# A change to a kernel

A Trainium2 kernel in raw Bass. Each change is traced through the code before it is run; then its result is given, and at the end why.

## The inputs

The reference program's inputs, by name, type and shape:

~~~text
x: float32 [16, 112, 256]
ctx_512: float32 [16, 375, 128]
L0_xattn_Wq: float32 [256, 256]
L0_xattn_bq: float32 [256]
L0_xattn_Wk: float32 [128, 256]
L0_xattn_bk: float32 [256]
L0_xattn_Wv: float32 [128, 256]
L0_xattn_bv: float32 [256]
L0_ffn_weight: float8_e4m3fn [256, 256]
L0_ffn_weight_scale: float32 []
L0_ffn_bias: float32 [256]
~~~

## The kernel

This version passes the check below.

~~~python
import concourse.bass as bass
from concourse import mybir
from contextlib import ExitStack
B, Q, DX = 16, 112, 256
K, DC = 375, 128
KP, KJ = 125, 3
PAIRS = B // 2
XC = DX // 128
FP8_MAX = 448.0
EPS = 1e-5
AMAX_FLOOR = 1e-12
CENTRE = -float(DX)
PAST = 2
XB_AT = ((0, 1), (2,), (3, 4), (5,), (6,), (7,)) + ((),) * 8
GROUPS = (range(0, 1), range(1, 2), range(2, 3), range(3, 4), range(4, 6), range(6, PAIRS))
def pairs_in(g):
    return slice(GROUPS[g].start, GROUPS[g].stop)
X_WHOLE = range(2, PAIRS - 1)
def x_landed(g):
    return 16 * sum(2 if n in X_WHOLE else 1 for n in GROUPS[g])
def groups_with(p):
    return sum(1 for pairs in GROUPS if pairs.start <= p.n)
class Pair:
    def __init__(self, half, k):
        self.half, self.k = half, k
    def back(self, pairs):
        return Pair(self.half, self.k - pairs)
    @property
    def n(self):
        return 2 * self.half + self.k
    @property
    def side(self):
        return self.k % 2
    @property
    def turn(self):
        return self.half + self.k // 2
    def exists(self):
        return not isinstance(self.half, int) or 0 <= self.n < PAIRS
def count(p, per=1, h=None, before=0):
    return 2 * per * p.half + (per * (p.k + PAST) + (per if h is None else h + 1) - before)
def xattn_ffn_kernel(nc, x, ctx, ctx_t, wq_t, wk_t, wv, bq, bv, w_t, w_scale, bias, out):
    fp32, bf16 = mybir.dt.float32, mybir.dt.bfloat16
    u8, u16, u32 = mybir.dt.uint8, mybir.dt.uint16, mybir.dt.uint32
    ALU, ACT, AX = mybir.AluOpType, mybir.ActivationFunctionType, mybir.AxisListType
    stack = ExitStack()
    with stack:
        def sb(name, shape, dt=fp32):
            return stack.enter_context(nc.sbuf_tensor(name, shape, dt))
        def ps(name, shape, dt=fp32):
            return stack.enter_context(nc.psum_tensor(name, shape, dt))
        def sem(name):
            return stack.enter_context(nc.semaphore(name))
        ident = sb("ident", [128, 128])
        ident_b = sb("ident_b", [128, 128], bf16)
        warm = sb("warm", [128, 512], bf16)
        wq_ts = sb("wq_ts", [128, XC, DX])
        wk_ts = sb("wk_ts", [128, XC, DC])
        bq_s = sb("bq_s", [128, XC])
        wqk = sb("wqk", [128, XC, DC])
        bqk = sb("bqk", [128, 1])
        wv_s = sb("wv_s", [128, DX])
        bv_b = sb("bv_b", [Q, DX])
        bias_b = sb("bias_b", [Q, DX])
        ws_s = sb("ws_s", [Q, 1])
        ws_neg = sb("ws_neg", [Q, 1])
        eps_s = sb("eps_s", [Q, 1])
        w8 = sb("w8", [128, XC, DX], u8)
        w_bits = sb("w_bits", [128, XC, DX], u16)
        w_mag = sb("w_mag", [128, XC, DX], u16)
        w_sign = sb("w_sign", [128, XC, DX], u16)
        w_sub = sb("w_sub", [128, XC, DX], bf16)
        w_abs = sb("w_abs", [128, XC, DX], bf16)
        w_b = sb("w_b", [128, XC, DX], bf16)
        x_s = sb("x_s", [128, PAIRS, 2, DX])
        ctx_s = sb("ctx_s", [128, PAIRS, 2, KJ, DC])
        ctx_ts = sb("ctx_ts", [DC, PAIRS, 2, K])
        stats_1 = sb("stats_1", [Q, PAIRS, 2, 6])
        moments_1 = sb("moments_1", [Q, PAIRS, 2, 2])
        log_var_1 = sb("log_var_1", [Q, PAIRS, 2])
        rstd_1 = sb("rstd_1", [Q, PAIRS, 2])
        neg_mean_1 = sb("neg_mean_1", [Q, PAIRS, 2])
        def two(name, shape, dt=fp32):
            return [sb(f"{name}_{i}", shape, dt) for i in range(2)]
        xn = two("xn", [Q, 2, DX])
        xn_t = two("xn_t", [128, XC, 2 * Q])
        tq_t = two("tq_t", [DC, 2, Q])
        xb = sb("xb", [Q, PAIRS, 2, DX])
        x1 = two("x1", [Q, 2, DX])
        x1b = two("x1b", [Q, 2, DX])
        sum_2 = two("sum_2", [Q, 2])
        xc = two("xc", [Q, 2, DX])
        square_sum = two("square_sum", [Q, 2])
        log_var_2 = two("log_var_2", [Q, 2])
        rstd_2 = two("rstd_2", [Q, 2])
        abs_max = two("abs_max", [Q, 2])
        q_step = two("q_step", [Q, 2])
        q_scale = two("q_scale", [Q, 2])
        out_scale = two("out_scale", [Q, 2])
        magnitude = two("magnitude", [Q, 2, DX], bf16)
        magic = two("magic", [Q, 2, DX], bf16)
        shifted = two("shifted", [Q, 2, DX])
        quant = two("quant", [Q, 2, DX], bf16)
        quant_t = two("quant_t", [128, XC, 2, Q], bf16)
        out_s = two("out_s", [Q, 2, DX])
        neg_max = sb("neg_max", [Q, 4])
        row_sum = sb("row_sum", [Q, 4])
        row_inv = sb("row_inv", [Q, 4])
        probs = two("probs", [Q, K])
        probs_t = two("probs_t", [KP, KJ, Q])
        pc_t = two("pc_t", [DC, Q])
        squares = sb("squares", [Q, DX])
        ps_x = ps("ps_x", [128, 512])
        ps_s = [ps(f"ps_s{i}", [128, 512]) for i in range(2)]
        ps_p = ps("ps_p", [128, 512])
        ps_o = [ps(f"ps_o{i}", [128, 512]) for i in range(2)]
        ps_q = ps("ps_q", [128, 1024], bf16)
        ps_f = ps("ps_f", [128, 512])
        wqk_in, bq_in, wv_in, w8_in = sem("wqk_in"), sem("bq_in"), sem("wv_in"), sem("w8_in")
        bv_in, bias_in, ws_in = sem("bv_in"), sem("bias_in"), sem("ws_in")
        x_in = [sem(f"x_in{i}") for i in range(len(GROUPS))]
        stats_ready, moments_ready = sem("stats_ready"), sem("moments_ready")
        neg_mean_1_ready = sem("neg_mean_1_ready")
        log_var_1_ready, rstd_1_ready = sem("log_var_1_ready"), sem("rstd_1_ready")
        ctx_in = [sem(f"ctx_in{i}") for i in range(PAIRS)]
        ctx_t_in = [sem(f"ctx_t_in{i}") for i in range(PAIRS)]
        stored = [sem(f"stored{i}") for i in range(2)]
        ident_set, ident_ready, wqk_made, wqk_ready = sem("ident_set"), sem("ident_ready"), sem("wqk_made"), sem("wqk_ready")
        eps_ready, ws_ready, w_step = sem("eps_ready"), sem("ws_ready"), sem("w_step")
        warm_set, second_quant_ready, first_xn_ready = sem("warm_set"), sem("second_quant_ready"), sem("first_xn_ready")
        counted = {"dve": [], "act": [], "pool": [], "pe": []}
        def counting(engine, name, per=1):
            counted[engine].append((sem(name), per))
            return counted[engine][-1][0]
        def start_counts(engine, name):
            for s, per in counted[name]:
                engine.sem_inc(s, PAST * per)
        pc_ready = counting("dve", "pc_ready", 2)
        max_ready = counting("dve", "max_ready", 2)
        inv_ready = counting("dve", "inv_ready")
        x1_ready = counting("dve", "x1_ready", 2)
        abs_max_ready = counting("dve", "abs_max_ready")
        q_step_ready = counting("dve", "q_step_ready")
        q_scale_ready = counting("dve", "q_scale_ready")
        out_scale_ready = counting("dve", "out_scale_ready")
        magic_ready = counting("dve", "magic_ready")
        shifted_ready = counting("dve", "shifted_ready", 2)
        out_ready = counting("dve", "out_ready", 2)
        xt_ready = counting("act", "xt_ready")
        tq_ready = counting("act", "tq_ready")
        probs_ready = counting("act", "probs_ready", 2)
        probs_t_ready = counting("act", "probs_t_ready", 2)
        square_sum_ready = counting("act", "square_sum_ready", 2)
        log_var_2_ready = counting("act", "log_var_2_ready")
        rstd_2_ready = counting("act", "rstd_2_ready")
        magnitude_ready = counting("act", "magnitude_ready", 2)
        quant_t_ready = counting("act", "quant_t_ready")
        xn_ready = counting("pool", "xn_ready")
        xb_ready = counting("pool", "xb_ready")
        xc_ready = counting("pool", "xc_ready", 2)
        x1b_ready = counting("pool", "x1b_ready")
        quant_ready = counting("pool", "quant_ready")
        xt_made = counting("pe", "xt_made")
        tq_made = counting("pe", "tq_made")
        scores_made = counting("pe", "scores_made", 2)
        probs_t_made = counting("pe", "probs_t_made", 2)
        pc_made = counting("pe", "pc_made", 2)
        attn_made = counting("pe", "attn_made", 2)
        quant_t_made = counting("pe", "quant_t_made")
        linear_made = counting("pe", "linear_made")
        ctx_rows = ctx.rearrange("(n h) (p j) d -> n p h j d", h=2, j=KJ)
        ctx_flat = ctx.rearrange("b k d -> (b k) d")
        ctx_cols = ctx_t.rearrange("(n h) d k -> n d h k", h=2)
        x_flat = x.rearrange("b q d -> (b q) d")
        x_all = x.rearrange("(n h) q d -> q n h d", h=2)
        out_rows = out.rearrange("(n h) q d -> n q h d", h=2)
        KP0 = 112
        LAST_LAG = 5
        def pipeline(engine, steps):
            for u in range(PAIRS + LAST_LAG):
                steps(Pair(0, u))
        def in_step(u, n):
            return isinstance(u.half, int) and u.n == n
        def is_last(p):
            return isinstance(p.half, int) and p.n == PAIRS - 1
        def run(stage, p, *h):
            if p.exists():
                stage(p, *h)
        block = stack.enter_context(nc.Block())
        @block.sync
        def _(sp):
            def load_x(g):
                for n in GROUPS[g]:
                    if n not in X_WHOLE:
                        sp.dma_start(x_s[0:Q, n], x_all[:, n]).then_inc(x_in[g], 16)
                    else:
                        for h in range(2):
                            first = (2 * n + h) * Q
                            sp.dma_start(x_s[:, n, h], x_flat[first:first + 128]).then_inc(x_in[g], 16)
            def load_ctx_t(n):
                sp.dma_start(ctx_ts[:, n], ctx_cols[n]).then_inc(ctx_t_in[n], 16)
            def load_ctx(n):
                if n < PAIRS - 1:
                    for h in range(2):
                        first = (2 * n + h) * K
                        sp.dma_start(ctx_s[:, n, h], ctx_flat[first:first + 128 * KJ].rearrange("(p j) d -> p j d", j=KJ))\
                            .then_inc(ctx_in[n], 16)
                    return
                sp.dma_start(ctx_s[0:KP0, n], ctx_rows[n, 0:KP0]).then_inc(ctx_in[n], 16)
                sp.dma_start(ctx_s[KP0:KP, n], ctx_rows[n, KP0:KP]).then_inc(ctx_in[n], 16)
            def store(p):
                sp.wait_ge(out_ready, count(p, 2))
                sp.dma_start(out_rows[p.n], out_s[p.side][:]).then_inc(stored[p.side], 16)
            load_x(0)
            sp.dma_start(wk_ts[:], wk_t.rearrange("(c p) n -> p c n", p=128)).then_inc(wqk_in, 16)
            sp.dma_start(wq_ts[:], wq_t.rearrange("(c p) n -> p c n", p=128)).then_inc(wqk_in, 16)
            sp.dma_start(bq_s[:], bq).then_inc(bq_in, 16)
            load_x(1)
            load_ctx_t(0)
            load_x(2)
            sp.dma_start(bv_b[:], bv.rearrange("(a n) -> a n", a=1).broadcast_to([Q, DX])).then_inc(bv_in, 16)
            load_ctx(0)
            load_x(3)
            sp.dma_start(wv_s[:], wv).then_inc(wv_in, 16)
            sp.dma_start(w8[:], w_t.rearrange("(c p) n -> p c n", p=128)).then_inc(w8_in, 16)
            load_ctx_t(1)
            load_ctx(1)
            load_x(4)
            load_ctx_t(2)
            load_ctx(2)
            load_x(5)
            sp.dma_start(bias_b[:], bias.rearrange("(a n) -> a n", a=1).broadcast_to([Q, DX])).then_inc(bias_in, 16)
            sp.dma_start(ws_s[:], w_scale.broadcast_to([Q, 1])).then_inc(ws_in, 16)
            for n in range(3, PAIRS):
                load_ctx_t(n)
                load_ctx(n)
            for n in range(PAIRS):
                store(Pair(0, n))
            for i in range(2):
                sp.wait_ge(stored[i], 16 * (1 + PAIRS // 2))
        @block.gpsimd
        def _(pool):
            def normalise_1(p):
                pool.wait_ge(neg_mean_1_ready, groups_with(p))
                pool.wait_ge(rstd_1_ready, groups_with(p))
                pool.wait_ge(xt_made, count(p.back(2)))
                for h in range(1 if p.n == 0 else 2):
                    last = pool.tensor_scalar(xn[p.side][:, h], x_s[0:Q, p.n, h], neg_mean_1[:, p.n, h:h + 1],
                                              rstd_1[:, p.n, h:h + 1], ALU.add, ALU.mult)
                last.then_inc(xn_ready, 1)
            def add_bv(p):
                pool.wait_ge(bv_in, 16)
                pool.wait_ge(x_in[groups_with(p) - 1], x_landed(groups_with(p) - 1))
                pool.tensor_tensor(xb[:, p.n], x_s[0:Q, p.n], bv_b[:].unsqueeze(1).broadcast_to([Q, 2, DX]),
                                   ALU.add).then_inc(xb_ready, 1)
            def centre_2(p, h):
                pool.wait_ge(x1_ready, count(p, 2, h))
                pool.wait_ge(square_sum_ready, count(p.back(2), 2))
                pool.wait_ge(shifted_ready, count(p.back(2), 2))
                pool.tensor_scalar(xc[p.side][:, h], x1[p.side][:, h], CENTRE, sum_2[p.side][:, h:h + 1],
                                   ALU.mult, ALU.add).then_inc(xc_ready, 1)
            def add_bias(p):
                pool.wait_ge(bias_in, 16)
                pool.wait_ge(x1_ready, count(p, 2))
                pool.wait_ge(out_ready, count(p.back(2), 2))
                pool.tensor_tensor(x1b[p.side][:], x1[p.side][:], bias_b[:].unsqueeze(1).broadcast_to([Q, 2, DX]),
                                   ALU.add).then_inc(x1b_ready, 1)
            def unshift(p):
                batches = 1 if is_last(p) else 2
                pool.wait_ge(shifted_ready, count(p, 2, batches - 1))
                pool.wait_ge(quant_t_made, count(p.back(2)))
                pool.tensor_tensor(quant[p.side][:, 0:batches], shifted[p.side][:, 0:batches],
                                   magic[p.side][:, 0:batches], ALU.subtract).then_inc(quant_ready, 1)
            def steps(u):
                run(centre_2, u.back(4), 0)
                run(centre_2, u.back(4), 1)
                run(unshift, u.back(5))
                run(add_bias, u.back(5))
                run(normalise_1, u)
                for n in XB_AT[u.n]:
                    add_bv(Pair(0, n))
            start_counts(pool, "pool")
            for m in (ident, ident_b):
                pool.memset(m[:], 0.0).then_inc(ident_set, 1)
            for n, m in enumerate((ident, ident_b)):
                pool.wait_ge(ident_set, n + 1)
                pool.affine_select(out=m[:], in_=m[:], compare_op=ALU.not_equal, fill=1.0, base=0,
                                   pattern=[[-1, 128]], channel_multiplier=1).then_inc(ident_ready, 1)
            pipeline(pool, steps)
        @block.scalar
        def _(act):
            def take_rstd_1(g):
                act.wait_ge(moments_ready, g + 1)
                act.activation(log_var_1[:, pairs_in(g)], moments_1[:, pairs_in(g), :, 1], ACT.Ln,
                               bias=eps_s[:, 0:1]).then_inc(log_var_1_ready, 1)
                act.wait_ge(log_var_1_ready, g + 1)
                act.activation(rstd_1[:, pairs_in(g)], log_var_1[:, pairs_in(g)], ACT.Exp,
                               scale=-0.5).then_inc(rstd_1_ready, 1)
            def evict_wqk():
                act.wait_ge(wqk_made, 1)
                act.activation(wqk[:], ps_s[0][:, 0:XC * DC], ACT.Copy).then_inc(wqk_ready, 1)
            def evict_bqk():
                act.wait_ge(wqk_made, 2)
                act.activation(bqk[:], ps_s[1][:, 0:1], ACT.Copy).then_inc(wqk_ready, 1)
            def evict_xt(p):
                act.wait_ge(xt_made, count(p))
                act.wait_ge(tq_made, count(p.back(2)))
                act.activation(xn_t[p.side][:], ps_x[:, 0:XC * 2 * Q], ACT.Copy).then_inc(xt_ready, 1)
            def evict_tq(p):
                act.wait_ge(tq_made, count(p))
                act.wait_ge(wqk_ready, 2)
                act.wait_ge(scores_made, count(p.back(2), 2))
                act.activation(tq_t[p.side][:], ps_x[:, 0:2 * Q], ACT.Identity, bias=bqk[:, 0:1]).then_inc(tq_ready, 1)
            def exp(p, h):
                slot = 2 * p.side + h
                act.wait_ge(max_ready, count(p, 2, h))
                act.wait_ge(probs_t_made, count(p.back(1), 2, h))
                act.activation(probs[h][:], ps_s[h][0:Q, 0:K], ACT.Exp, bias=neg_max[:, slot:slot + 1],
                               accum_out=row_sum[:, slot:slot + 1]).then_inc(probs_ready, 1)
            def evict_probs_t(p, h):
                act.wait_ge(probs_t_made, count(p, 2, h))
                act.wait_ge(pc_made, count(p.back(1), 2, h))
                act.activation(probs_t[h][:], ps_p[0:KP, 0:KJ * Q], ACT.Copy).then_inc(probs_t_ready, 1)
            def sum_squares(p, h):
                act.wait_ge(xc_ready, count(p, 2, h))
                act.wait_ge(square_sum_ready, count(p, 2, h, before=1))
                act.activation(squares[:], xc[p.side][:, h], ACT.Square,
                               accum_out=square_sum[p.side][:, h:h + 1]).then_inc(square_sum_ready, 1)
            def take_log_2(p):
                act.wait_ge(square_sum_ready, count(p, 2))
                act.activation(log_var_2[p.side][:], square_sum[p.side][:], ACT.Ln, bias=eps_s[:, 0:1],
                               scale=1.0 / (DX * CENTRE * CENTRE)).then_inc(log_var_2_ready, 1)
            def take_rstd_2(p):
                act.wait_ge(log_var_2_ready, count(p))
                act.wait_ge(out_scale_ready, count(p.back(2)))
                act.activation(rstd_2[p.side][:], log_var_2[p.side][:], ACT.Exp, scale=-0.5).then_inc(rstd_2_ready, 1)
            def take_magnitude(p, h):
                act.wait_ge(q_scale_ready, count(p))
                act.wait_ge(magic_ready, count(p.back(2)))
                act.activation(magnitude[p.side][:, h], xc[p.side][:, h], ACT.Abs,
                               scale=q_scale[p.side][:, h:h + 1]).then_inc(magnitude_ready, 1)
            def evict_quant_t(p):
                act.wait_ge(quant_t_made, count(p))
                act.wait_ge(linear_made, count(p.back(2)))
                act.activation(quant_t[p.side][:], ps_q[:, 0:XC * 2 * Q], ACT.Copy).then_inc(quant_t_ready, 1)
            def steps(u):
                if in_step(u, 0):
                    take_rstd_1(0)
                    evict_wqk()
                run(exp, u.back(1), 0)
                run(take_log_2, u.back(3))
                run(take_rstd_2, u.back(4))
                run(evict_xt, u)
                if in_step(u, 0):
                    evict_bqk()
                    take_rstd_1(1)
                run(evict_probs_t, u.back(1), 0)
                run(exp, u.back(1), 1)
                run(evict_quant_t, u.back(4))
                run(evict_tq, u)
                if in_step(u, 0):
                    take_rstd_1(2)
                if in_step(u, 1):
                    take_rstd_1(3)
                if in_step(u, 3):
                    take_rstd_1(4)
                if in_step(u, 4):
                    take_rstd_1(5)
                run(sum_squares, u.back(2), 0)
                run(sum_squares, u.back(2), 1)
                run(evict_probs_t, u.back(1), 1)
                run(take_magnitude, u.back(2), 0)
                run(take_magnitude, u.back(2), 1)
            act.preload_act_table_set("natural_log_exp_and_others")
            start_counts(act, "act")
            act.wait_ge(eps_ready, 1)
            pipeline(act, steps)
        @block.vector
        def _(dve):
            def take_moments_1(g):
                dve.wait_ge(x_in[g], x_landed(g))
                for n in GROUPS[g]:
                    for h in range(2):
                        last = dve.bn_stats(stats_1[:, n, h], x_s[0:Q, n, h])
                last.then_inc(stats_ready, 1)
                dve.wait_ge(stats_ready, g + 1)
                for n in GROUPS[g]:
                    for h in range(2):
                        last = dve.bn_aggr(moments_1[:, n, h], stats_1[:, n, h])
                last.then_inc(moments_ready, 1)
                dve.wait_ge(moments_ready, g + 1)
                dve.tensor_scalar(neg_mean_1[:, pairs_in(g)], moments_1[:, pairs_in(g), :, 0], -1.0, None,
                                  ALU.mult).then_inc(neg_mean_1_ready, 1)
            def normalise_first_second():
                dve.wait_ge(neg_mean_1_ready, 1)
                dve.wait_ge(rstd_1_ready, 1)
                dve.tensor_scalar(xn[0][:, 1], x_s[0:Q, 0, 1], neg_mean_1[:, 0, 1:2], rstd_1[:, 0, 1:2],
                                  ALU.add, ALU.mult).then_inc(first_xn_ready, 1)
            def evict_pc(p, h):
                dve.wait_ge(pc_made, count(p, 2, h))
                dve.wait_ge(attn_made, count(p.back(1), 2, h))
                dve.tensor_copy(pc_t[h][:], ps_o[h][:, 0:Q]).then_inc(pc_ready, 1)
            def row_max(p, h):
                slot = 2 * p.side + h
                dve.wait_ge(scores_made, count(p, 2, h))
                dve.tensor_reduce(neg_max[:, slot:slot + 1], ps_s[h][0:Q, 0:K], AX.X, ALU.max,
                                  negate=True).then_inc(max_ready, 1)
            def invert_sums(p):
                at = slice(2 * p.side, 2 * p.side + 2)
                dve.wait_ge(probs_ready, count(p, 2))
                dve.reciprocal(row_inv[:, at], row_sum[:, at]).then_inc(inv_ready, 1)
            def residual_1(p, h):
                slot = 2 * p.side + h
                dve.wait_ge(attn_made, count(p, 2, h))
                dve.wait_ge(inv_ready, count(p))
                dve.wait_ge(xb_ready, count(p))
                dve.wait_ge(xc_ready, count(p.back(2), 2))
                dve.wait_ge(x1b_ready, count(p.back(2)))
                dve.scalar_tensor_tensor(x1[p.side][:, h], ps_o[h][0:Q, DC:DC + DX], row_inv[:, slot:slot + 1],
                                         xb[:, p.n, h], ALU.mult, ALU.add,
                                         accum_out=sum_2[p.side][:, h:h + 1]).then_inc(x1_ready, 1)
            def take_abs_max(p):
                dve.wait_ge(xc_ready, count(p, 2))
                dve.tensor_reduce(abs_max[p.side][:], xc[p.side][:], AX.X, ALU.max,
                                  apply_absolute_value=True).then_inc(abs_max_ready, 1)
            def take_q_step(p):
                dve.wait_ge(abs_max_ready, count(p))
                dve.tensor_scalar(q_step[p.side][:], abs_max[p.side][:], -CENTRE * AMAX_FLOOR * EPS ** 0.5,
                                  1.0 / FP8_MAX, ALU.max, ALU.mult).then_inc(q_step_ready, 1)
            def take_q_scale(p):
                dve.wait_ge(q_step_ready, count(p))
                dve.wait_ge(magnitude_ready, count(p.back(2), 2))
                dve.reciprocal(q_scale[p.side][:], q_step[p.side][:]).then_inc(q_scale_ready, 1)
            def take_out_scale(p):
                dve.wait_ge(rstd_2_ready, count(p))
                dve.scalar_tensor_tensor(out_scale[p.side][:], q_step[p.side][:], ws_neg[:, 0:1], rstd_2[p.side][:],
                                         ALU.mult, ALU.mult).then_inc(out_scale_ready, 1)
            def take_magic(p):
                dve.wait_ge(magnitude_ready, count(p, 2))
                dve.wait_ge(quant_ready, count(p.back(2)))
                dve.tensor_scalar(magic[p.side][:], magnitude[p.side][:], 1.5 * 2.0 ** -6, 2.0 ** 20,
                                  ALU.max, ALU.mult).then_inc(magic_ready, 1)
            def shift(p, h):
                dve.wait_ge(magic_ready, count(p))
                dve.scalar_tensor_tensor(shifted[p.side][:, h], xc[p.side][:, h], q_scale[p.side][:, h:h + 1],
                                         magic[p.side][:, h], ALU.mult, ALU.add).then_inc(shifted_ready, 1)
            def unshift_second(p):
                dve.wait_ge(shifted_ready, count(p, 2))
                dve.wait_ge(quant_t_made, count(p.back(2)))
                dve.tensor_tensor(quant[p.side][:, 1], shifted[p.side][:, 1], magic[p.side][:, 1],
                                  ALU.subtract).then_inc(second_quant_ready, 1)
            def residual_2(p, h):
                dve.wait_ge(linear_made, count(p))
                dve.wait_ge(x1b_ready, count(p))
                dve.wait_ge(out_scale_ready, count(p))
                dve.wait_ge(stored[p.side], 16 * (p.turn + 1))
                dve.scalar_tensor_tensor(out_s[p.side][:, h], ps_f[0:Q, h * DX:(h + 1) * DX],
                                         out_scale[p.side][:, h:h + 1], x1b[p.side][:, h],
                                         ALU.mult, ALU.add).then_inc(out_ready, 1)
            def after_step(i):
                dve.wait_ge(w_step, i)
            def decode_weights():
                dve.wait_ge(w8_in, 16)
                dve.tensor_copy(w_bits[:], w8[:]).then_inc(w_step, 1)
                after_step(1)
                dve.tensor_scalar(w_mag[:], w_bits[:], 0x7F, 4, ALU.bitwise_and, ALU.logical_shift_left).then_inc(w_step, 1)
                dve.tensor_scalar(w_sign[:], w_bits[:], 0x80, 8, ALU.bitwise_and, ALU.logical_shift_left).then_inc(w_step, 1)
                after_step(2)
                dve.tensor_scalar(w_sub[:], w_mag[:], 7.0 * 2 ** 4, 2.0 ** -13, ALU.min, ALU.mult).then_inc(w_step, 1)
            def finish_weights():
                after_step(4)
                dve.scalar_tensor_tensor(w_abs[:], w_mag[:].bitcast(bf16), 2.0 ** 120, w_sub[:],
                                         ALU.mult, ALU.max).then_inc(w_step, 1)
                after_step(5)
                dve.tensor_tensor(w_b[:].bitcast(u16), w_abs[:].bitcast(u16), w_sign[:],
                                  ALU.bitwise_or).then_inc(w_step, 1)
            def scale_weight_scale():
                dve.wait_ge(ws_in, 16)
                dve.tensor_scalar(ws_neg[:], ws_s[:], 1.0 / CENTRE, None, ALU.mult).then_inc(ws_ready, 1)
                dve.wait_ge(ws_ready, 1)
            def steps(u):
                if in_step(u, 0):
                    take_moments_1(0)
                    normalise_first_second()
                    take_moments_1(1)
                    take_moments_1(2)
                run(residual_2, u.back(4), 0)
                run(row_max, u, 0)
                run(row_max, u, 1)
                if in_step(u, 0):
                    take_moments_1(3)
                run(residual_2, u.back(4), 1)
                run(take_magic, u.back(2))
                run(evict_pc, u.back(1), 1)
                run(residual_1, u.back(1), 0)
                run(shift, u.back(2), 0)
                run(residual_1, u.back(1), 1)
                run(shift, u.back(2), 1)
                if is_last(u.back(2)):
                    unshift_second(u.back(2))
                run(invert_sums, u)
                if in_step(u, 1):
                    decode_weights()
                    finish_weights()
                if in_step(u, 2):
                    scale_weight_scale()
                    take_moments_1(4)
                if in_step(u, 3):
                    take_moments_1(5)
                run(take_out_scale, u.back(3))
                run(take_abs_max, u.back(1))
                run(evict_pc, u, 0)
                run(take_q_step, u.back(1))
                run(take_q_scale, u.back(1))
            dve.memset(warm[:], 0.0).then_inc(warm_set, 1)
            start_counts(dve, "dve")
            for i in range(2):
                dve.sem_inc(stored[i], 16)
            dve.memset(eps_s[:], EPS).then_inc(eps_ready, 1)
            pipeline(dve, steps)
        @block.tensor
        def _(pe):
            def keep_warm(products):
                for _ in range(products):
                    pe.matmul(ps_f[:], warm[:, 0:128], warm[:], start=True, stop=True)
            def transpose_x(p):
                pe.wait_ge(xn_ready, count(p))
                if p.n == 0:
                    pe.wait_ge(first_xn_ready, 1)
                pe.wait_ge(tq_ready, count(p.back(1)))
                for c in range(XC):
                    for h in range(2):
                        at = (2 * c + h) * Q
                        last = pe.transpose(ps_x[:, at:at + Q], xn[p.side][:, h, 128 * c:128 * (c + 1)], ident[0:Q, 0:Q])
                last.then_inc(xt_made, 1)
            def project(p):
                pe.wait_ge(wqk_ready, 1)
                pe.wait_ge(xt_ready, count(p))
                for c in range(XC):
                    last = pe.matmul(ps_x[:, 0:2 * Q], wqk[:, c], xn_t[p.side][:, c], start=c == 0, stop=c == XC - 1)
                last.then_inc(tq_made, 1)
            def score(p, h):
                pe.wait_ge(tq_ready, count(p))
                pe.wait_ge(ctx_t_in[p.n], 16)
                pe.wait_ge(probs_ready, count(p.back(1), 2, h))
                pe.matmul(ps_s[h][0:Q, 0:K], tq_t[p.side][:, h], ctx_ts[:, p.n, h], start=True, stop=True)\
                    .then_inc(scores_made, 1)
            def transpose_probs(p, h):
                pe.wait_ge(probs_ready, count(p, 2, h))
                pe.wait_ge(probs_t_ready, count(p, 2, h, before=1))
                for j in range(KJ):
                    last = pe.transpose(ps_p[0:KP, j * Q:(j + 1) * Q], probs[h][:, j * KP:(j + 1) * KP], ident[0:Q, 0:Q])
                last.then_inc(probs_t_made, 1)
            def attend(p, h):
                pe.wait_ge(probs_t_ready, count(p, 2, h))
                pe.wait_ge(ctx_in[p.n], 32)
                pe.wait_ge(x1_ready, count(p.back(1), 2, h))
                for j in range(KJ):
                    last = pe.matmul(ps_o[h][:, 0:Q], ctx_s[0:KP, p.n, h, j], probs_t[h][:, j], start=j == 0, stop=j == KJ - 1)
                last.then_inc(pc_made, 1)
            def value(p, h):
                pe.wait_ge(wv_in, 16)
                pe.wait_ge(pc_ready, count(p, 2, h))
                pe.matmul(ps_o[h][0:Q, DC:DC + DX], pc_t[h][:], wv_s[:], start=True, stop=True).then_inc(attn_made, 1)
            def transpose_quant(p):
                pe.wait_ge(quant_ready, count(p))
                if is_last(p):
                    pe.wait_ge(second_quant_ready, 1)
                pe.wait_ge(quant_t_ready, count(p.back(1)))
                for c in range(XC):
                    for h in range(2):
                        at = (2 * c + h) * Q
                        last = pe.transpose(ps_q[:, at:at + Q], quant[p.side][:, h, 128 * c:128 * (c + 1)], ident_b[0:Q, 0:Q])
                last.then_inc(quant_t_made, 1)
            def linear(p):
                pe.wait_ge(w_step, 6)
                pe.wait_ge(quant_t_ready, count(p))
                pe.wait_ge(out_ready, count(p.back(1), 2))
                for h in range(2):
                    for c in range(XC):
                        last = pe.matmul(ps_f[0:Q, h * DX:(h + 1) * DX], quant_t[p.side][:, c, h], w_b[:, c],
                                         start=c == 0, stop=c == XC - 1)
                last.then_inc(linear_made, 1)
            def steps(u):
                run(score, u.back(1), 0)
                run(score, u.back(1), 1)
                run(transpose_x, u)
                if in_step(u, 0):
                    make_bqk()
                    keep_warm(2)
                run(attend, u.back(2), 1)
                run(value, u.back(2), 0)
                run(transpose_quant, u.back(4))
                run(transpose_probs, u.back(1), 0)
                run(value, u.back(2), 1)
                run(project, u)
                if in_step(u, 0):
                    keep_warm(1)
                run(attend, u.back(1), 0)
                run(transpose_probs, u.back(1), 1)
                run(linear, u.back(4))
            def make_bqk():
                pe.wait_ge(bq_in, 16)
                for e in range(XC):
                    last = pe.matmul(ps_s[1][:, 0:1], wk_ts[:, e], bq_s[:, e:e + 1], start=e == 0, stop=e == XC - 1)
                last.then_inc(wqk_made, 1)
            start_counts(pe, "pe")
            pe.wait_ge(warm_set, 1)
            keep_warm(7)
            pe.wait_ge(wqk_in, 32)
            for i in range(XC):
                for e in range(XC):
                    last = pe.matmul(ps_s[0][:, i * DC:(i + 1) * DC], wq_ts[:, e, 128 * i:128 * (i + 1)], wk_ts[:, e],
                                     start=e == 0, stop=e == XC - 1)
            last.then_inc(wqk_made, 1)
            pe.wait_ge(ident_ready, 2)
            pipeline(pe, steps)
def kernel(x, ctx_512, L0_xattn_Wq, L0_xattn_bq, L0_xattn_Wk, L0_xattn_bk, L0_xattn_Wv, L0_xattn_bv,
           L0_ffn_weight, L0_ffn_weight_scale, L0_ffn_bias):
    import numpy as np
    import concourse.bacc as bacc
    from concourse.bass_utils import run_bass_kernel_spmd
    ctx = np.asarray(ctx_512)
    arrays = {
        "x": np.asarray(x),
        "ctx": ctx,
        "ctx_t": ctx.reshape(B, KP, KJ, DC).transpose(0, 3, 2, 1).reshape(B, DC, K),
        "wq_t": np.asarray(L0_xattn_Wq).T,
        "wk_t": np.asarray(L0_xattn_Wk).T,
        "wv": np.asarray(L0_xattn_Wv),
        "bq": np.asarray(L0_xattn_bq).reshape(XC, 128).T,
        "bv": np.asarray(L0_xattn_bv),
        "w_t": np.asarray(L0_ffn_weight).T.view(np.uint8),
        "w_scale": np.asarray(L0_ffn_weight_scale).reshape(1, 1),
        "bias": np.asarray(L0_ffn_bias),
    }
    arrays = {f"in_{k}": np.ascontiguousarray(v) for k, v in arrays.items()}
    nc = bacc.Bacc("TRN2", target_bir_lowering=False, num_devices=1)
    args = [nc.dram_tensor(k, v.shape, mybir.dt.from_np(v.dtype), kind="ExternalInput").ap() for k, v in arrays.items()]
    args.append(nc.dram_tensor("out_0", (B, Q, DX), mybir.dt.float32, kind="ExternalOutput").ap())
    xattn_ffn_kernel(nc, *args)
    return run_bass_kernel_spmd(nc, [arrays], core_ids=[0]).results[0]["out_0"]
~~~

## The check

Each version is built for the chip and then run in the instruction-level simulator with its race detector on. The run must end, and the outputs must be finite and agree with the reference within bounds. A version can fail by a data race, a semaphore race, a deadlock, NaN or inf, wrong values, a read of memory that it has not written, or a refusal by the build. The simulator fills memory that was never written with NaN and refuses most reads of bytes that still belong to an earlier tile. The race detector takes semaphore waits and drains, with what follows from them, as order. Queue order serves between TensorE's matmuls and transposes, except in the row-tile case below; on another engine it does not order a compute instruction's write after an earlier compute instruction's read, whatever the distance. It also counts as data races, when nothing orders them, two engines on one PSUM bank and 32-partition quadrant, reads included; two matmuls from different row tiles of one tiling mode into one bank and quadrant; and two Pool instructions in which different Q7 cores both read or both write the same 16 partitions, the cores being counted from each operand's start partition. A wait on an engine's compute instruction covers its earlier compute instructions. Most reads of SBUF or PSUM bytes last written under another tensor's name are refused, padding included.

## Change 1, to the kernel above

~~~diff
--- before.py
+++ after.py
@@ -87,6 +87,7 @@
         xb = sb("xb", [Q, PAIRS, 2, DX])
         x1 = two("x1", [Q, 2, DX])
         x1b = two("x1b", [Q, 2, DX])
+        last_x1b = sb("last_x1b", [Q, 2, DX])
         sum_2 = two("sum_2", [Q, 2])
         xc = two("xc", [Q, 2, DX])
         square_sum = two("square_sum", [Q, 2])
@@ -126,7 +127,12 @@
         stored = [sem(f"stored{i}") for i in range(2)]
         ident_set, ident_ready, wqk_made, wqk_ready = sem("ident_set"), sem("ident_ready"), sem("wqk_made"), sem("wqk_ready")
         eps_ready, ws_ready, w_step = sem("eps_ready"), sem("ws_ready"), sem("w_step")
-        warm_set, second_quant_ready, first_xn_ready = sem("warm_set"), sem("second_quant_ready"), sem("first_xn_ready")
+        warm_set, first_xn_ready = sem("warm_set"), sem("first_xn_ready")
+        last_abs_max_ready, last_q_step_ready, last_q_scale_ready = sem("last_abs_max_ready"), sem("last_q_step_ready"), sem("last_q_scale_ready")
+        last_magnitude_ready, last_magic_ready, last_shifted_ready = sem("last_magnitude_ready"), sem("last_magic_ready"), sem("last_shifted_ready")
+        last_quant_ready, last_quant_t_made, last_quant_t_ready = sem("last_quant_ready"), sem("last_quant_t_made"), sem("last_quant_t_ready")
+        last_linear_made, last_out_ready, last_stored = sem("last_linear_made"), sem("last_out_ready"), sem("last_stored")
+        last_x1b_ready = sem("last_x1b_ready")
         counted = {"dve": [], "act": [], "pool": [], "pe": []}
         def counting(engine, name, per=1):
             counted[engine].append((sem(name), per))
@@ -174,14 +180,12 @@
         x_all = x.rearrange("(n h) q d -> q n h d", h=2)
         out_rows = out.rearrange("(n h) q d -> n q h d", h=2)
         KP0 = 112
-        LAST_LAG = 5
-        def pipeline(engine, steps):
-            for u in range(PAIRS + LAST_LAG):
+        LAST = Pair(0, PAIRS - 1)
+        def pipeline(turns, steps):
+            for u in range(turns):
                 steps(Pair(0, u))
         def in_step(u, n):
             return isinstance(u.half, int) and u.n == n
-        def is_last(p):
-            return isinstance(p.half, int) and p.n == PAIRS - 1
         def run(stage, p, *h):
             if p.exists():
                 stage(p, *h)
@@ -233,10 +237,14 @@
             for n in range(3, PAIRS):
                 load_ctx_t(n)
                 load_ctx(n)
-            for n in range(PAIRS):
+            for n in range(PAIRS - 1):
                 store(Pair(0, n))
-            for i in range(2):
-                sp.wait_ge(stored[i], 16 * (1 + PAIRS // 2))
+            for h in range(2):
+                sp.wait_ge(last_out_ready, h + 1)
+                sp.dma_start(out_rows[LAST.n][:, h], out_s[LAST.side][:, h]).then_inc(last_stored, 16)
+            sp.wait_ge(stored[0], 16 * (1 + PAIRS // 2))
+            sp.wait_ge(stored[1], 16 * (PAIRS // 2))
+            sp.wait_ge(last_stored, 32)
         @block.gpsimd
         def _(pool):
             def normalise_1(p):
@@ -265,11 +273,14 @@
                 pool.tensor_tensor(x1b[p.side][:], x1[p.side][:], bias_b[:].unsqueeze(1).broadcast_to([Q, 2, DX]),
                                    ALU.add).then_inc(x1b_ready, 1)
             def unshift(p):
-                batches = 1 if is_last(p) else 2
-                pool.wait_ge(shifted_ready, count(p, 2, batches - 1))
+                pool.wait_ge(shifted_ready, count(p, 2))
                 pool.wait_ge(quant_t_made, count(p.back(2)))
-                pool.tensor_tensor(quant[p.side][:, 0:batches], shifted[p.side][:, 0:batches],
-                                   magic[p.side][:, 0:batches], ALU.subtract).then_inc(quant_ready, 1)
+                pool.tensor_tensor(quant[p.side][:], shifted[p.side][:], magic[p.side][:],
+                                   ALU.subtract).then_inc(quant_ready, 1)
+            def add_bias_to_last():
+                pool.wait_ge(x1_ready, count(LAST, 2))
+                pool.tensor_tensor(last_x1b[:], x1[LAST.side][:], bias_b[:].unsqueeze(1).broadcast_to([Q, 2, DX]),
+                                   ALU.add).then_inc(last_x1b_ready, 1)
             def steps(u):
                 run(centre_2, u.back(4), 0)
                 run(centre_2, u.back(4), 1)
@@ -285,7 +296,16 @@
                 pool.wait_ge(ident_set, n + 1)
                 pool.affine_select(out=m[:], in_=m[:], compare_op=ALU.not_equal, fill=1.0, base=0,
                                    pattern=[[-1, 128]], channel_multiplier=1).then_inc(ident_ready, 1)
-            pipeline(pool, steps)
+            pipeline(PAIRS + 2, steps)
+            centre_2(LAST.back(1), 0)
+            centre_2(LAST.back(1), 1)
+            unshift(LAST.back(2))
+            add_bias(LAST.back(2))
+            centre_2(LAST, 0)
+            centre_2(LAST, 1)
+            unshift(LAST.back(1))
+            add_bias(LAST.back(1))
+            add_bias_to_last()
         @block.scalar
         def _(act):
             def take_rstd_1(g):
@@ -370,10 +390,45 @@
                 run(evict_probs_t, u.back(1), 1)
                 run(take_magnitude, u.back(2), 0)
                 run(take_magnitude, u.back(2), 1)
+            def take_last_magnitude(h):
+                act.wait_ge(last_q_scale_ready, h + 1)
+                act.wait_ge(magic_ready, count(LAST.back(2)))
+                act.activation(magnitude[LAST.side][:, h], xc[LAST.side][:, h], ACT.Abs,
+                               scale=q_scale[LAST.side][:, h:h + 1]).then_inc(last_magnitude_ready, 1)
+            def evict_last_quant_t(h):
+                act.wait_ge(last_quant_t_made, h + 1)
+                act.wait_ge(linear_made, count(LAST.back(2)))
+                act.activation(quant_t[LAST.side][:, :, h],
+                               ps_q[:, 0:XC * 2 * Q].rearrange("p (c h q) -> p c h q", c=XC, h=2)[:, :, h],
+                               ACT.Copy).then_inc(last_quant_t_ready, 1)
             act.preload_act_table_set("natural_log_exp_and_others")
             start_counts(act, "act")
             act.wait_ge(eps_ready, 1)
-            pipeline(act, steps)
+            pipeline(PAIRS, steps)
+            take_rstd_2(LAST.back(3))
+            exp(LAST, 0)
+            exp(LAST, 1)
+            evict_probs_t(LAST, 0)
+            evict_quant_t(LAST.back(3))
+            evict_probs_t(LAST, 1)
+            take_log_2(LAST.back(2))
+            take_rstd_2(LAST.back(2))
+            sum_squares(LAST.back(1), 0)
+            sum_squares(LAST.back(1), 1)
+            take_magnitude(LAST.back(1), 0)
+            take_magnitude(LAST.back(1), 1)
+            evict_quant_t(LAST.back(2))
+            take_log_2(LAST.back(1))
+            take_rstd_2(LAST.back(1))
+            sum_squares(LAST, 0)
+            take_last_magnitude(0)
+            take_last_magnitude(1)
+            sum_squares(LAST, 1)
+            take_log_2(LAST)
+            take_rstd_2(LAST)
+            evict_quant_t(LAST.back(1))
+            evict_last_quant_t(0)
+            evict_last_quant_t(1)
         @block.vector
         def _(dve):
             def take_moments_1(g):
@@ -443,11 +498,42 @@
                 dve.wait_ge(magic_ready, count(p))
                 dve.scalar_tensor_tensor(shifted[p.side][:, h], xc[p.side][:, h], q_scale[p.side][:, h:h + 1],
                                          magic[p.side][:, h], ALU.mult, ALU.add).then_inc(shifted_ready, 1)
-            def unshift_second(p):
-                dve.wait_ge(shifted_ready, count(p, 2))
-                dve.wait_ge(quant_t_made, count(p.back(2)))
-                dve.tensor_tensor(quant[p.side][:, 1], shifted[p.side][:, 1], magic[p.side][:, 1],
-                                  ALU.subtract).then_inc(second_quant_ready, 1)
+            def take_last_abs_max(h):
+                dve.wait_ge(xc_ready, count(LAST, 2, h))
+                dve.tensor_reduce(abs_max[LAST.side][:, h:h + 1], xc[LAST.side][:, h], AX.X, ALU.max,
+                                  apply_absolute_value=True).then_inc(last_abs_max_ready, 1)
+            def take_last_scales(h):
+                dve.wait_ge(last_abs_max_ready, h + 1)
+                dve.tensor_scalar(q_step[LAST.side][:, h:h + 1], abs_max[LAST.side][:, h:h + 1],
+                                  -CENTRE * AMAX_FLOOR * EPS ** 0.5, 1.0 / FP8_MAX,
+                                  ALU.max, ALU.mult).then_inc(last_q_step_ready, 1)
+                dve.wait_ge(last_q_step_ready, h + 1)
+                dve.wait_ge(magnitude_ready, count(LAST.back(2), 2))
+                dve.reciprocal(q_scale[LAST.side][:, h:h + 1], q_step[LAST.side][:, h:h + 1]).then_inc(last_q_scale_ready, 1)
+            def quantise_last(h):
+                dve.wait_ge(last_magnitude_ready, h + 1)
+                dve.wait_ge(quant_ready, count(LAST.back(2)))
+                dve.tensor_scalar(magic[LAST.side][:, h], magnitude[LAST.side][:, h], 1.5 * 2.0 ** -6, 2.0 ** 20,
+                                  ALU.max, ALU.mult).then_inc(last_magic_ready, 1)
+                dve.wait_ge(last_magic_ready, h + 1)
+                dve.scalar_tensor_tensor(shifted[LAST.side][:, h], xc[LAST.side][:, h], q_scale[LAST.side][:, h:h + 1],
+                                         magic[LAST.side][:, h], ALU.mult, ALU.add).then_inc(last_shifted_ready, 1)
+                dve.wait_ge(last_shifted_ready, h + 1)
+                dve.wait_ge(quant_t_made, count(LAST.back(2)))
+                dve.tensor_tensor(quant[LAST.side][:, h], shifted[LAST.side][:, h], magic[LAST.side][:, h],
+                                  ALU.subtract).then_inc(last_quant_ready, 1)
+            def take_last_out_scale():
+                dve.wait_ge(last_q_step_ready, 2)
+                dve.wait_ge(rstd_2_ready, count(LAST))
+                dve.scalar_tensor_tensor(out_scale[LAST.side][:], q_step[LAST.side][:], ws_neg[:, 0:1], rstd_2[LAST.side][:],
+                                         ALU.mult, ALU.mult).then_inc(out_scale_ready, 1)
+            def residual_2_last(h):
+                dve.wait_ge(last_linear_made, h + 1)
+                dve.wait_ge(last_x1b_ready, 1)
+                dve.wait_ge(out_scale_ready, count(LAST))
+                dve.wait_ge(stored[LAST.side], 16 * (LAST.turn + 1))
+                dve.scalar_tensor_tensor(out_s[LAST.side][:, h], ps_s[h][0:Q, 0:DX], out_scale[LAST.side][:, h:h + 1],
+                                         last_x1b[:, h], ALU.mult, ALU.add).then_inc(last_out_ready, 1)
             def residual_2(p, h):
                 dve.wait_ge(linear_made, count(p))
                 dve.wait_ge(x1b_ready, count(p))
@@ -495,8 +581,6 @@
                 run(shift, u.back(2), 0)
                 run(residual_1, u.back(1), 1)
                 run(shift, u.back(2), 1)
-                if is_last(u.back(2)):
-                    unshift_second(u.back(2))
                 run(invert_sums, u)
                 if in_step(u, 1):
                     decode_weights()
@@ -516,7 +600,46 @@
             for i in range(2):
                 dve.sem_inc(stored[i], 16)
             dve.memset(eps_s[:], EPS).then_inc(eps_ready, 1)
-            pipeline(dve, steps)
+            pipeline(PAIRS - 1, steps)
+            residual_2(LAST.back(4), 0)
+            row_max(LAST, 0)
+            row_max(LAST, 1)
+            residual_2(LAST.back(4), 1)
+            evict_pc(LAST.back(1), 1)
+            residual_1(LAST.back(1), 0)
+            take_magic(LAST.back(2))
+            residual_1(LAST.back(1), 1)
+            shift(LAST.back(2), 0)
+            shift(LAST.back(2), 1)
+            invert_sums(LAST)
+            evict_pc(LAST, 0)
+            take_out_scale(LAST.back(3))
+            take_abs_max(LAST.back(1))
+            take_q_step(LAST.back(1))
+            take_q_scale(LAST.back(1))
+            residual_2(LAST.back(3), 0)
+            evict_pc(LAST, 1)
+            residual_1(LAST, 0)
+            residual_2(LAST.back(3), 1)
+            residual_1(LAST, 1)
+            take_magic(LAST.back(1))
+            shift(LAST.back(1), 0)
+            take_out_scale(LAST.back(2))
+            take_last_abs_max(0)
+            take_last_scales(0)
+            shift(LAST.back(1), 1)
+            take_last_abs_max(1)
+            take_last_scales(1)
+            residual_2(LAST.back(2), 0)
+            quantise_last(0)
+            residual_2(LAST.back(2), 1)
+            quantise_last(1)
+            take_out_scale(LAST.back(1))
+            residual_2(LAST.back(1), 0)
+            residual_2(LAST.back(1), 1)
+            take_last_out_scale()
+            residual_2_last(0)
+            residual_2_last(1)
         @block.tensor
         def _(pe):
             def keep_warm(products):
@@ -563,8 +686,6 @@
                 pe.matmul(ps_o[h][0:Q, DC:DC + DX], pc_t[h][:], wv_s[:], start=True, stop=True).then_inc(attn_made, 1)
             def transpose_quant(p):
                 pe.wait_ge(quant_ready, count(p))
-                if is_last(p):
-                    pe.wait_ge(second_quant_ready, 1)
                 pe.wait_ge(quant_t_ready, count(p.back(1)))
                 for c in range(XC):
                     for h in range(2):
@@ -598,6 +719,19 @@
                 run(attend, u.back(1), 0)
                 run(transpose_probs, u.back(1), 1)
                 run(linear, u.back(4))
+            def transpose_last_quant(h):
+                pe.wait_ge(last_quant_ready, h + 1)
+                pe.wait_ge(quant_t_ready, count(LAST.back(1)))
+                for c in range(XC):
+                    at = (2 * c + h) * Q
+                    last = pe.transpose(ps_q[:, at:at + Q], quant[LAST.side][:, h, 128 * c:128 * (c + 1)], ident_b[0:Q, 0:Q])
+                last.then_inc(last_quant_t_made, 1)
+            def last_linear(h):
+                pe.wait_ge(last_quant_t_ready, h + 1)
+                pe.wait_ge(probs_ready, count(LAST, 2, h))
+                for c in range(XC):
+                    last = pe.matmul(ps_s[h][0:Q, 0:DX], quant_t[LAST.side][:, c, h], w_b[:, c], start=c == 0, stop=c == XC - 1)
+                last.then_inc(last_linear_made, 1)
             def make_bqk():
                 pe.wait_ge(bq_in, 16)
                 for e in range(XC):
@@ -613,7 +747,28 @@
                                      start=e == 0, stop=e == XC - 1)
             last.then_inc(wqk_made, 1)
             pe.wait_ge(ident_ready, 2)
-            pipeline(pe, steps)
+            pipeline(PAIRS, steps)
+            score(LAST, 0)
+            score(LAST, 1)
+            attend(LAST.back(1), 1)
+            value(LAST.back(1), 0)
+            transpose_probs(LAST, 0)
+            value(LAST.back(1), 1)
+            transpose_quant(LAST.back(3))
+            transpose_probs(LAST, 1)
+            attend(LAST, 0)
+            linear(LAST.back(3))
+            attend(LAST, 1)
+            value(LAST, 0)
+            value(LAST, 1)
+            transpose_quant(LAST.back(2))
+            linear(LAST.back(2))
+            transpose_quant(LAST.back(1))
+            linear(LAST.back(1))
+            transpose_last_quant(0)
+            transpose_last_quant(1)
+            last_linear(0)
+            last_linear(1)
 def kernel(x, ctx_512, L0_xattn_Wq, L0_xattn_bq, L0_xattn_Wk, L0_xattn_bk, L0_xattn_Wv, L0_xattn_bv,
            L0_ffn_weight, L0_ffn_weight_scale, L0_ffn_bias):
     import numpy as np
~~~

### Trace

1. Diff, in order.
- SBUF: new `last_x1b` [Q, 2, DX].
- Semaphores: `second_quant_ready` goes, thirteen `last_*` arrive.
- `pipeline` takes a turn count; `LAST = Pair(0, 7)` (side 1, turn 3); `is_last` goes.
- SP: stores pairs 0..6 as before, the last pair in two halves on `last_stored`.
- Pool: `unshift` always does both halves; new `add_bias_to_last`; 10 turns plus a tail.
- ACT: `take_last_magnitude(h)`, `evict_last_quant_t(h)` (reads ps_q, writes quant_t[1]); 8 turns plus a tail.
- DVE: per-half last chain, `residual_2_last` (reads ps_s[h]); 7 turns plus a tail.
- PE: `transpose_last_quant(h)` (writes ps_q), `last_linear(h)` (writes ps_s[h]); 8 turns plus a tail.

2. Are all stages still run once? Pool at u=9 ends with centre_2(5), unshift(4), add_bias(4); the tail has centre_2 for 6 and 7, unshift and add_bias for 5 and 6, then the last bias. XB_AT has 14 entries, so index 9 is in range. ACT at u=7 ends with exp(6), take_log_2(4), take_rstd_2(3), evict_quant_t(3), take_magnitude(5); the tail begins with take_rstd_2(4) and exp(7). DVE at u=6 ends with row_max(6), residual_1(5), shift(4), take_out_scale(3), take_q_scale(5); the tail begins with residual_2(3), row_max(7). PE at u=7 ends with score(6), attend(6,0), transpose_quant(3), linear(3); the tail begins with score(7), attend(6,1). Nothing is missing or doubled.

3. Does any wait name a count that pair 7 no longer reaches? Pair 7 no longer increments abs_max_ready, q_step_ready, q_scale_ready, magic_ready, shifted_ready, out_ready, magnitude_ready, quant_ready, quant_t_made, quant_t_ready, linear_made or x1b_ready. The tail asks for pair 7 only on max, probs, probs_t, pc, attn, x1, xc, square_sum, log_var_2, rstd_2, inv, xb and out_scale, all still counted. `stored[1]` starts at 16 and gets pairs 1, 3, 5: 64, which equals `16 * (PAIRS // 2)` and also residual_2_last's `16 * (LAST.turn + 1)`. `stored[0]` gets four stores: 80 = 16 * 5. Totals agree.

4. Does the tail close a cycle? PE value(6,1) follows transpose_probs(7,0), which needs exp(7,0), which needs row_max(7,0), placed before residual_1(6,1) on DVE: satisfied. PE attend(7,0) needs x1_ready(6,0), already issued. DVE residual_2(4,0) needs linear(4), which precedes attend(7,1) on PE and needs evict_quant_t(4), before evict_probs_t(7,1) on ACT. ACT stops at evict_quant_t(5) until PE has passed value(7,1); that needs evict_pc(7,1), which DVE issues after residual_2(4,0). ACT take_last_magnitude(1) needs `last_q_scale_ready` 2, which DVE gives before residual_2(5,0). PE linear(6) needs out_ready(5), after quantise_last(0), whose magnitude is already issued by then. Pool centre_2(7) follows add_bias(5), which needs only out_ready(3). The queues advance to the end.

5. Are the reused side-1 buffers safe on DVE? take_last_scales(0) overwrites q_step[1] right after take_out_scale(5) read it. Its `wait_ge(last_abs_max_ready, h + 1)` is met by an instruction after that read on the same engine, and such a wait covers earlier ones. shift(5)'s read of q_scale[1] is covered likewise. The magnitude read by take_magic(5) is covered by `magic_ready, count(LAST.back(2))`; magic and shifted by `quant_ready, count(LAST.back(2))`; quant by `quant_t_made, count(LAST.back(2))`. out_scale[1] was last read by residual_2(5); linear(6) waits out_ready(5) and residual_2(6) waits linear_made(6), both before take_last_out_scale. The ACT side: take_log_2(7) waits square_sum(7), issued after take_rstd_2(5), the old reader of log_var_2[1]. Closed.

6. New names: `last_x1b` is written by Pool before `last_x1b_ready`, and residual_2_last waits for it. bias_b has landed, since Pool waited `bias_in` in add_bias. The SBUF growth is 2 KiB.

7. ps_s reuse: last_linear(h) writes ps_s[h] after `probs_ready, count(LAST, 2, h)`, so exp has finished reading. residual_2_last(0) on ps_s[0] may overlap last_linear(1) on ps_s[1], but those are different banks. quant_t[1] is protected by `linear_made, count(LAST.back(2))`.

8. ps_q is different: [128, 1024] bf16 is 2048 bytes per partition, a single bank. PE issues `transpose_last_quant(0)` then `transpose_last_quant(1)`. The first writes columns 0..111 and 224..335, the second 112..223 and 336..447, all in that bank over 128 partitions. ACT's evict_last_quant_t(0) starts on `last_quant_t_made` 1 and reads that bank on all four quadrants.

Does anything hold the second transpose until that read is done? Its waits are `last_quant_ready, h + 1` (2) and `quant_t_ready, count(LAST.back(1))`. The latter is ACT's evict_quant_t(6), which stands before evict_last_quant_t(0) in ACT's queue and so says nothing about it. The former comes from quantise_last(1) on DVE, whose waits are last_magnitude_ready 2, quant_ready(5), quant_t_made(5) and its own steps; none follows from `last_quant_t_ready`. PE first waits `last_quant_t_ready` in last_linear, after both transposes.

9. In the other direction, does the read wait for the second transpose? evict_last_quant_t(0) waits for `last_quant_t_made` 1, reached by the first alone. So PE's write and ACT's read are unordered both ways. Disjoint columns do not help: the Trainium skill's PSUM page says two engines on the same bank and quadrant collide even at disjoint columns, reads included. transpose_quant for the ordinary pairs avoids this because one increment follows all four transposes and the next pair waits for quant_t_ready.

10. Remaining: evict_last_quant_t's two operands are both [128, 2, 112]; the ps_q slice is a strided PSUM read on ACT, element-aligned. The two half stores share `last_stored` and only the total of 32 is awaited, which is unambiguous. Each new semaphore has one incrementing engine or queue.

11. Weighing: queues, counts and SBUF reuse close. The only fault is PE's transpose_last_quant(1) beside ACT's evict_last_quant_t(0) in the single ps_q bank. The absence of ordering holds on every schedule, so a race detector that goes by waits should report it. Forecast: a data race as a PSUM bank conflict.

Verdict before the run: it fails with a data race (chance of passing: 4 in 100).

### Result

The version failed with a data race.

~~~text
PsumBankConflict: PSUM bank conflict (core 0): Activation READ(ps_q) and the earlier PE WRITE(ps_q) both use PSUM bank 6, partitions 0-31, and nothing orders them: the earlier instruction is PE instruction #252 and engine Activation is only synchronized with PE instructions through #250.
Prior Instruction I-1673 :  PE Matmult out=[dt.bfloat16@ps_q_set+336:[[1024, 128], [1, 112]]] in=[dt.bfloat16@ident_b_set:[[128, 112], [1, 112]], dt.bfloat16@quant_1_set+384:[[512, 112], [1, 128]]] start_tensor_calc=True stop_tensor_calc=True is_transpose=True tile_size=(128, 128) tile_position=(0, 0)  update:S[last_quant_t_made]++1
Current Instruction I-665 : ACT Activation wait:S[linear_made]>=8 out=[dt.bfloat16@quant_t_1_set:[[448, 128], [224, 2], [1, 112]]] in=[dt.bfloat16@ps_q_set:[[1024, 128], [224, 2], [1, 112]], 0, 1, 0] func=ActivationFunctionType.Copy  update:S[last_quant_t_ready]++1
~~~

## Trying a fix

Steps 8 and 9 found it. PE #252, at ps_q+336, is the last transpose of `transpose_last_quant(1)`; Activation's read is `evict_last_quant_t(0)`, synchronized only through #250, the end of the first half. `last_linear(0)` already waits for that read, so it can stand between the halves.

~~~diff
--- before.py
+++ after.py
@@ -767,6 +767,6 @@
             linear(LAST.back(1))
             transpose_last_quant(0)
+            last_linear(0)
             transpose_last_quant(1)
-            last_linear(0)
             last_linear(1)
 def kernel(x, ctx_512, L0_xattn_Wq, L0_xattn_bq, L0_xattn_Wk, L0_xattn_bk, L0_xattn_Wv, L0_xattn_bv,
~~~

`last_linear(0)` waits for `last_quant_t_ready` 1, so every transpose of the second half now follows the first read of ps_q. That eviction needs only the first transposes, linear(5) and earlier ACT work, none of it behind the moved call, so no cycle closes. The matmuls write ps_s[0] after exp(7,0), and no count changes. The remaining risk is a second fault in the long tail that stayed hidden; the other buffers traced again appear ordered. Chance of passing: 93 in 100.

The patched version passed the check.

The run confirms that `last_linear(0)` between the halves removes the conflict and that none was hidden behind it; the patched version was not run on a chip. It cures the fault. Half 1's transposes give up their overlap with the first eviction and also queue behind two matmuls of `last_linear(0)`. A wait for `last_quant_t_ready` 1 before half 1's transposes would order the same pair directly.

## Why change 1 failed

TensorE's write and ScalarE's read may not meet in one PSUM bank and quadrant, even at disjoint columns; the rule stands in the message and in the Trainium skill's PSUM page. Before the change one increment followed all four transposes of a pair, and the next pair waited `quant_t_ready`, so `ps_q` had one user at a time.

On a chip. The PSUM page reports `PSUM_COLLISION` for a TensorE write against a ScalarE read, with wrong data read. Whether they overlap in time in this kernel is not run.

The trace in hindsight. The forecast was right. Steps 8 and 9 decided it, and they hold. Two of the trace's lists with "only" are too short, without harm to the forecast. Step 3 leaves out `scores_made`, which `row_max(LAST, h)` awaits for pair 7, and `tq_ready`, which `score(LAST, h)` awaits for it; both are still counted. Step 4 says that add_bias(5) needs only out_ready(3), but it also waits `bias_in` and `x1_ready` of pair 5, which come without a cycle. Recounted: `stored[1]` 16 + 3 * 16 = 64, `stored[0]` 16 + 4 * 16 = 80, thirteen `last_*` semaphores, 2 KiB for `last_x1b`. The pass of the patched version, which moves one PE call and leaves all counts and the other queues alone, agrees with steps 3 to 7 on deadlock and buffer reuse in the simulator. The trace named no second fault, and the run showed none.

To carry over. When one PSUM hand-over from TensorE to another engine is split into parts with an increment each, check that the next part's write goes to another bank or to other quadrants, or is ordered before or after the previous part's read; disjoint columns of one bank and quadrant do not suffice.
